# A change to a kernel

A Trainium2 kernel in Tile for eight cores. Each change is traced through the code before it is run; then its result is given, and at the end why.

## The inputs

From the reference program:

~~~python
kernel_name = 'mk_seq_preln_d1_jaxref_r4_a30834'
~~~

The reference program's inputs, by name, type and shape, before any split over the cores:

~~~text
L0_attn_x: bfloat16 [8, 512, 256]
L0_attn_w_aq: bfloat16 [256, 8, 128]
L0_attn_w_ak: bfloat16 [256, 8, 128]
L0_attn_w_av: bfloat16 [256, 8, 128]
L0_attn_w_ao: bfloat16 [8, 128, 256]
L0_ffn_centroids: bfloat16 [8, 256]
L0_ffn_ln_g: bfloat16 [8, 256]
L0_ffn_ln_b: bfloat16 [8, 256]
L0_ffn_w1: bfloat16 [8, 1024, 256]
L0_ffn_b1: bfloat16 [8, 1024]
L0_ffn_w2: bfloat16 [8, 256, 1024]
L0_ffn_b2: bfloat16 [8, 256]
~~~

## The kernel

This version passes the check below.

~~~python
import numpy as np
import ml_dtypes
import concourse.bass as bass
from concourse import mybir
from concourse.masks import make_identity
from concourse.replica_groups import get_cc_xor_peer_info
A = mybir.AluOpType
AF = mybir.ActivationFunctionType
AX = mybir.AxisListType
BF = mybir.dt.bfloat16
F32 = mybir.dt.float32
U32 = mybir.dt.uint32
I16 = mybir.dt.int16
I32 = mybir.dt.int32
ET = mybir.EngineType
PSUM = bass.MemoryType.PSUM
CORES = ("core_a", "core_b", "hbm")
T, D, H, DH, E, F = 512, 256, 8, 128, 8, 1024
NT = T // 128
CAP = 112
EPS = 1e-5
QK_LIMIT = float((60 * DH) ** 2)
def input_shard_spec():
    return {
        "L0_attn_x": (CORES, None, None),
        "L0_ffn_w1": (CORES, None, None),
        "L0_ffn_w2": (CORES, None, None),
    }
def _rope_tables():
    half = DH // 2
    pos = np.arange(T, dtype=np.float32)
    dims = np.arange(half, dtype=np.float32)
    freqs = np.power(np.float32(10000.0), -dims / np.float32(half)).astype(np.float32)
    ang = freqs[:, None] * pos[None, :]
    cos = np.concatenate([np.cos(ang)] * 2, axis=0)
    sin = np.concatenate([np.sin(ang)] * 2, axis=0)
    return np.stack([cos, sin], axis=1).astype(ml_dtypes.bfloat16)
def kernel(tc, ins, outs):
    nc = tc.nc
    V, S, G, PE = nc.vector, nc.scalar, nc.gpsimd, nc.tensor
    groups = [list(range(8))]
    pid = nc.sync.partition_id()
    rope_dram = nc.inline_tensor(_rope_tables(), name="rope_tables")
    with (
        tc.tile_pool(name="const", bufs=1) as cp,
        tc.tile_pool(name="work", bufs=2) as wp,
        tc.tile_pool(name="psum", bufs=2, space=PSUM) as pp,
    ):
        def big(dtype=F32):
            return pp.tile([128, 2, 512], F32, name="big", tag="big", bufs=2)
        def small_ps(shape, dtype=F32):
            if small_tag[0] == "big":
                return pp.tile(shape, dtype, name="sm", tag="big", bufs=2)
            return pp.tile(shape, dtype, name="sm", tag="sm", bufs=4)
        small_tag = ["sm"]
        def load(shape, src, name, tag=None, dtype=BF):
            t = cp.tile(shape, dtype, name=name, tag=tag or name)
            nc.sync.dma_start(out=t[:], in_=src)
            return t
        xin = cp.tile([128, NT, D], BF, name="xin")
        xv = ins["L0_attn_x"][0].rearrange("(n p) d -> p n d", p=128)
        for i in range(2):
            nc.sync.dma_start(out=xin[:, 2 * i:2 * i + 2, :], in_=xv[:, 2 * i:2 * i + 2, :])
        w1n = load([128, 8, D], ins["L0_ffn_w1"][0].rearrange("(n p) d -> p n d", p=128), "w1n")
        wq = load([128, 2, H, DH], ins["L0_attn_w_aq"][:, :, :].rearrange("(n p) h d -> p n h d", p=128), "wq")
        wk = load([128, 2, H, DH], ins["L0_attn_w_ak"][:, :, :].rearrange("(n p) h d -> p n h d", p=128), "wk")
        rows = cp.tile([8, 3 * D + F], BF, name="rows")
        nc.sync.dma_start(out=rows[:, 0:D], in_=ins["L0_ffn_centroids"][:, :])
        nc.sync.dma_start(out=rows[:, D:2 * D], in_=ins["L0_ffn_ln_g"][:, :])
        nc.sync.dma_start(out=rows[:, 2 * D:3 * D], in_=ins["L0_ffn_ln_b"][:, :])
        nc.sync.dma_start(out=rows[:, 3 * D:3 * D + F], in_=ins["L0_ffn_b1"][:, :])
        rope = load([128, 2, T], rope_dram[:, :, :], "rope")
        wv = load([128, 2, H, DH], ins["L0_attn_w_av"][:, :, :].rearrange("(n p) h d -> p n h d", p=128), "wv")
        w2n = load([128, 2, F], ins["L0_ffn_w2"][0].rearrange("(n p) f -> p n f", p=128), "w2n")
        WX = D + 16
        wo = cp.tile([128, H, WX], BF, name="wo")
        nc.sync.dma_start(out=wo[:, :, 0:D], in_=ins["L0_attn_w_ao"][:, :, :].rearrange("h d m -> d h m"))
        b2r = load([8, D], ins["L0_ffn_b2"][:, :], "b2r")
        warm = cp.tile([128, 512], BF, name="warm")
        V.memset(warm[:], 0.0)
        ident = cp.tile([128, 128], BF, name="ident")
        make_identity(nc, ident[:])
        ones = cp.tile([128, 128], BF, name="ones")
        V.memset(ones[:], 1.0)
        mean = cp.tile([128, 128], BF, name="mean")
        V.memset(mean[:], 1.0 / D)
        halves = cp.tile([128, 2], BF, name="halves")
        V.memset(halves[:], 0.0)
        V.memset(halves[0:64, 0:1], 1.0)
        V.memset(halves[64:128, 1:2], 1.0)
        nhalf = cp.tile([128, 4], F32, name="nhalf")
        V.memset(nhalf[:], -0.5)
        eoff = cp.tile([1, E], BF, name="eoff")
        for e in range(E):
            V.memset(eoff[:, e:e + 1], float(e * CAP))
        order = tc.manual_schedule(engines={ET.PE, ET.DVE})
        order.__enter__()
        ps = small_ps([128, 512])
        for i in range(8):
            PE.matmul(ps[:], warm[:, 0:128], warm[:], start=True, stop=True)
        xrT = cp.tile([128, 2, T], BF, name="xrT")
        ps = small_ps([128, 2, T], BF)
        for t in range(NT):
            for d in range(2):
                PE.transpose(ps[:, d, t * 128:(t + 1) * 128], xin[:, t, d * 128:(d + 1) * 128], ident[:])
        S.activation(xrT[:], ps[:], AF.Copy)
        wmine = cp.tile([128, 2, 2048], BF, name="wmine")
        wall = cp.tile([128, 2, E, 2048], BF, name="wall")
        def prep_weights(half):
            for q in range(2):
                ps = small_ps([128, 8, 128], BF)
                for j in range(8):
                    if half == 0:
                        PE.transpose(ps[:, j, :], w1n[:, j, q * 128:(q + 1) * 128], ident[:])
                    else:
                        fb, dh = 4 * q + j // 2, j % 2
                        PE.transpose(ps[:, j, :], w2n[:, dh, fb * 128:(fb + 1) * 128], ident[:])
                dst = wmine[:, half, q * 1024:(q + 1) * 1024].rearrange("p (a b) -> p a b", a=8)
                S.activation(dst, ps[:], AF.Copy)
        xn = cp.tile([128, NT, D], BF, name="xn", tag="t_xn")
        xT = cp.tile([128, 2, T], BF, name="xT")
        wqk = cp.tile([128, 2, 8, 2, 2, 64], BF, name="wqk", tag="wqk")
        psx = small_ps([128, 2, T], BF)
        def split_heads(which, w):
            V.tensor_copy(
                wqk[:, which, :, :, :, :].rearrange("p g c h d -> p g h c d"),
                w[:].rearrange("p m (g h) (c d) -> p (m g) h c d", h=2, c=2),
            )
        if True:
            for i in range(2):
                mv = wp.tile([128, 2, 2], F32, name="mv1", bufs=2)
                for t in range(2):
                    st = wp.tile([128, 6], F32, name="st1", bufs=4)
                    V.bn_stats(st[:], xin[:, 2 * i + t, :])
                    V.bn_aggr(mv[:, t, :], st[:])
                rs = wp.tile([128, 2], F32, name="rs1", bufs=2)
                V.tensor_scalar(rs[:], mv[:, :, 1], EPS, None, A.add)
                G.tensor_tensor(rs[:], rs[:], nhalf[:, 0:2], A.pow)
                if i == 0:
                    mv0, rs0 = mv, rs
            prep_weights(0)
            for i, (mv, rs) in enumerate(((mv0, rs0), (mv, rs))):
                for t in range(2):
                    n = 2 * i + t
                    V.tensor_scalar(xn[:, n, :], xin[:, n, :], mv[:, t, 0:1], rs[:, t:t + 1], A.subtract, A.mult)
                    for d in range(2):
                        PE.transpose(psx[:, d, n * 128:(n + 1) * 128], xn[:, n, d * 128:(d + 1) * 128], ident[:])
            split_heads(0, wq)
            V.tensor_copy(xT[:], psx[:])
            split_heads(1, wk)
        ab = cp.tile([128, 4, 2, 2, T], BF, name="ab", tag="ab")
        raws, sqs, tops = {}, {}, {}
        def project(hp, which):
            ps = big()
            for c in range(2):
                for m in range(2):
                    PE.matmul(
                        ps[:, c, :], wqk[:, which, 4 * m + hp, c, :, :].rearrange("p h d -> p (h d)"), xT[:, m, :],
                        start=(m == 0), stop=(m == 1),
                    )
            raw = wp.tile([128, 2, T], BF, name="raw", bufs=3)
            S.activation(raw[:], ps[:], AF.Copy)
            raws[hp, which] = raw
            sq = wp.tile([128, 2, T], BF, name="sq", bufs=2)
            if hp == 1 or hp + which == 0:
                G.tensor_tensor(sq[:], raw[:], raw[:], A.mult)
            elif hp > 1 and which == 0:
                V.tensor_tensor(sq[:], raw[:], raw[:], A.mult)
            else:
                S.activation(sq[:], ps[:], AF.Square)
            sqs.setdefault(hp, []).append(sq)
        def rotate(hp, which):
            raw = raws[hp, which]
            m1 = wp.tile([128, 2, T], BF, name="m1", bufs=1)
            m2 = wp.tile([128, 2, T], BF, name="m2", bufs=1)
            V.tensor_tensor(m1[:], raw[:], rope[:, 0:1, :].broadcast_to([128, 2, T]), A.mult)
            (G if (hp, which) == (3, 1) else V).tensor_tensor(m2[:], raw[:], rope[:, 1:2, :].broadcast_to([128, 2, T]), A.mult)
            V.tensor_tensor(ab[:, hp, which, 0, :], m1[:, 0, :], m2[:, 1, :], A.subtract)
            V.tensor_tensor(ab[:, hp, which, 1, :], m1[:, 1, :], m2[:, 0, :], A.add)
        vaug = cp.tile([128, NT, H, DH + 1], BF, name="vaug")
        G.memset(vaug[:, :, :, DH:DH + 1], 1.0)
        def project_v(t):
            ps = big()
            for c in range(2):
                for m in range(2):
                    PE.matmul(
                        ps[:, c, :], xT[:, m, t * 128:(t + 1) * 128], wv[:, m, 4 * c:4 * c + 4, :],
                        start=(m == 0), stop=(m == 1),
                    )
            S.activation(vaug[:, t, :, 0:DH], ps[:].rearrange("p a (b c) -> p (a b) c", b=4), AF.Copy)
        place = {0: (0, 0), 1: (1, 0), 2: (2, 0), 3: (1, 384)}
        onrm = cp.tile([128, NT, H, DH], BF, name="onrm", tag="onrm")
        oT = cp.tile([128, H, T], BF, name="oT")
        pts = {}
        ops = {}
        def scores(hp, n):
            width = (512, 512, 256)[n]
            ps = big()
            for j in (j for j in range(4) if place[j][0] == n):
                o = place[j][1]
                w = (4 - j) * 128
                for c in range(2):
                    for h in range(2):
                        rows_ = slice(h * 64, (h + 1) * 64)
                        PE.matmul(
                            ps[:, h, o:o + w], ab[rows_, hp, 1, c, j * 128:(j + 1) * 128],
                            ab[rows_, hp, 0, c, j * 128:T],
                            start=(c == 0), stop=(c == 1),
                        )
            pt = wp.tile([128, 2, width], BF, name=f"pt{n}")
            S.activation(pt[:], ps[:, :, 0:width], AF.Exp, scale=esc[:, hp:hp + 1])
            for j in (j for j in range(4) if place[j][0] == n):
                o = place[j][1]
                G.affine_select(
                    pt[:, :, o:o + 128], pt[:, :, o:o + 128], [[0, 2], [1, 128]], A.is_ge, 0.0,
                    base=0, channel_multiplier=-1,
                )
            pts[hp, n] = pt
        esc = cp.tile([128, 4], F32, name="esc")
        bps = {}
        def bound(hp, which):
            if which == 0:
                bps[hp] = small_ps([128, 2, NT, 2])
            ps = bps[hp]
            if True:
                for t in range(NT):
                    for c in range(2):
                        PE.matmul(
                            ps[:, which, t, :], sqs[hp][which][:, c, t * 128:(t + 1) * 128], halves[:],
                            start=(c == 0), stop=(c == 1),
                        )
            if which == 0:
                return
            top = wp.tile([128, 2, 2], BF, name="top")
            V.tensor_reduce(top[:], ps[:].rearrange("p w t h -> p w h t"), AX.X, A.max)
            tops[hp] = top
        def bound2(hp):
            pt_ = small_ps([2, 2, 128], BF)
            for which in range(2):
                PE.transpose(pt_[:, which, :], tops[hp][:, which, :], ident[:])
            lim = wp.tile([2, 2], F32, name="lim")
            V.tensor_reduce(lim[:], pt_[:], AX.X, A.max)
            bad = wp.tile([2, 1], BF, name="bad")
            V.tensor_scalar(bad[:], lim[:, 0:1], lim[:, 1:2], QK_LIMIT, A.mult, A.is_gt)
            tops[hp] = bad
        def bound3(hp):
            pc = small_ps([128, 1])
            PE.matmul(pc[:], ones[0:2, :], tops[hp][:], start=True, stop=True)
            V.tensor_scalar(esc[:, hp:hp + 1], pc[:], 0.5, 1.0 / DH, A.is_lt, A.mult)
        def av(hp, i):
            ps = small_ps([128, 2, DH + 1])
            for h in range(2):
                for j in range(i + 1):
                    n, o = place[j]
                    o += (i - j) * 128
                    PE.matmul(
                        ps[:, h, :], pts[hp, n][:, h, o:o + 128], vaug[:, j, 2 * hp + h, :],
                        start=(j == 0), stop=(j == i),
                    )
            ops[hp, i] = ps
        def norm(hp, i):
            ps = ops[hp, i]
            rl = wp.tile([128, 2, 1], F32, name="rl", bufs=4)
            V.reciprocal(rl[:], ps[:, :, DH:DH + 1])
            if hp < 2 or i % 2 == 0:
                V.tensor_tensor(
                    onrm[:, i, 2 * hp:2 * hp + 2, :], ps[:, :, 0:DH], rl[:].broadcast_to([128, 2, DH]), A.mult
                )
            else:
                for h in range(2):
                    S.activation(onrm[:, i, 2 * hp + h, :], ps[:, h, 0:DH], AF.Copy, scale=rl[:, h, :])
        flips = {}
        def flip(hp, blocks=range(NT)):
            if hp not in flips:
                flips[hp] = small_ps([128, 2, T], BF)
            for h in range(2):
                for i in blocks:
                    PE.transpose(flips[hp][:, h, i * 128:(i + 1) * 128], onrm[:, i, 2 * hp + h, :], ident[:])
            cols = slice(blocks[0] * 128, (blocks[-1] + 1) * 128)
            if blocks[0] == 2:
                S.activation(oT[:, 2 * hp:2 * hp + 2, cols], flips[hp][:, :, cols], AF.Copy)
            else:
                V.tensor_copy(oT[:, 2 * hp:2 * hp + 2, cols], flips[hp][:, :, cols])
        slotrow = cp.tile([128, T], I16, name="slotrow")
        slotcol = cp.tile([128, E], F32, name="slotcol")
        G.iota(slotcol[:], [[CAP, E]], base=0, channel_multiplier=1, allow_small_or_imprecise_dtypes=True)
        iota = cp.tile([128, E * CAP], I16, name="iota", tag="w2n")
        G.iota(iota[:], [[1, E * CAP]], base=0, channel_multiplier=0)
        iota8 = cp.tile([128, 1, E], F32, name="iota8")
        G.iota(iota8[:, 0, :], [[1, E]], base=0, channel_multiplier=0, allow_small_or_imprecise_dtypes=True)
        upper = cp.tile([128, 128], BF, name="upper")
        G.affine_select(upper[:], ones[:], [[1, 128]], A.is_gt, 0.0, base=0, channel_multiplier=-1)
        cT = cp.tile([128, 2, 16], BF, name="cT")
        colp = cp.tile([128, 12, 8], F32, name="colp")
        woT = cp.tile([128, 2, H, DH], BF, name="woT", tag="wk")
        def columns():
            ps = small_ps([128, 14, 8], BF)
            for c in range(14):
                PE.transpose(ps[:, c, :], rows[:, c * 128:(c + 1) * 128], ident[0:8, 0:8])
            cen = wp.tile([128, 2, E], BF, name="cen", bufs=1)
            V.tensor_copy(cen[:], ps[:, 0:2, :])
            V.tensor_copy(colp[:], ps[:, 2:14, :])
            pc = small_ps([128, 1, E])
            for m in range(2):
                PE.matmul(pc[:, 0, :], mean[:], cen[:, m, :], start=(m == 0), stop=(m == 1))
            cc_ = wp.tile([128, 2, E], F32, name="cc_", bufs=1)
            V.tensor_tensor(cc_[:], cen[:], pc[:].broadcast_to([128, 2, E]), A.subtract)
            V.tensor_copy(cT[:, :, 0:E], cc_[:])
            V.tensor_tensor(cT[:, :, E:2 * E], cc_[:], cT[:, :, 0:E], A.subtract)
        def flip_wo(m):
            ps = small_ps([128, H, DH], BF)
            for h in range(H):
                PE.transpose(ps[:, h, :], wo[:, h, m * 128:(m + 1) * 128], ident[:])
            S.activation(woT[:, m, :, :], ps[:], AF.Copy)
        def project_centroids():
            ps = small_ps([128, H, 8])
            for h in range(H):
                for k in range(4):
                    m, part = k // 2, k % 2
                    PE.matmul(
                        ps[:, h, :], woT[:, m, h, :], cT[:, m, part * 8:(part + 1) * 8], start=(k == 0), stop=(k == 3)
                    )
            V.tensor_copy(wo[:, :, D:D + 8], ps[:])
            V.tensor_tensor(wo[:, :, D + 8:D + 16], ps[:], wo[:, :, D:D + 8], A.subtract)
        def send_weights():
            with tc.collective(replica_groups=groups, shared_outs=[wall[:]], sems=2) as cc:
                incs = [
                    cc.remote_dma_broadcast_einops(
                        wall[:, half, :, :], wmine[:, half, :], remote_sem=cc.sems[half], repeat="R p f -> S p R f"
                    )
                    for half in range(2)
                ]
                for half in range(2):
                    cc.wait_inc(cc.sems[half], incs[half], acquire=[wall[:, half, :, :]])
        def avn(hp, i):
            av(hp, i)
            norm(hp, i)
        order.__exit__(None, None, None)
        project(0, 0)
        project(0, 1)
        rotate(0, 0)
        rotate(0, 1)
        project_v(0)
        project_v(1)
        project(1, 0)
        project(1, 1)
        bound(0, 0)
        bound(0, 1)
        project_v(2)
        rotate(1, 0)
        bound2(0)
        project_v(3)
        bound3(0)
        prep_weights(1)
        send_weights()
        columns()
        scores(0, 0)
        rotate(1, 1)
        scores(0, 1)
        bound(1, 0)
        bound(1, 1)
        project(2, 0)
        bound2(1)
        scores(0, 2)
        project(2, 1)
        bound3(1)
        avn(0, 0)
        avn(0, 1)
        rotate(2, 0)
        scores(1, 0)
        avn(0, 2)
        avn(0, 3)
        rotate(2, 1)
        scores(1, 1)
        bound(2, 0)
        bound(2, 1)
        flip(0)
        scores(1, 2)
        bound2(2)
        project(3, 0)
        project(3, 1)
        bound3(2)
        avn(1, 0)
        avn(1, 1)
        rotate(3, 0)
        scores(2, 0)
        bound(3, 0)
        bound(3, 1)
        avn(1, 2)
        avn(1, 3)
        scores(2, 1)
        bound2(3)
        rotate(3, 1)
        flip_wo(0)
        scores(2, 2)
        flip(1)
        avn(2, 0)
        flip_wo(1)
        avn(2, 1)
        bound3(3)
        scores(3, 0)
        avn(2, 2)
        scores(3, 1)
        avn(2, 3)
        scores(3, 2)
        project_centroids()
        flip(2)
        zn = cp.tile([128, NT, D], BF, name="zn", tag="t_xn")
        base = cp.tile([128, NT, D], F32, name="base", tag="wq")
        onehot = cp.tile([128, NT, E], BF, name="onehot")
        mx = cp.tile([128, NT, 8], F32, name="mx")
        mi = cp.tile([128, NT, 8], U32, name="mi")
        slot = cp.tile([128, NT, 1], F32, name="slot")
        rs2 = cp.tile([128, NT, 2], F32, name="rs2")
        mvs = cp.tile([128, NT, 2], F32, name="mvs")
        idx = cp.tile([128, NT, 1], F32, name="idx")
        pm = cp.tile([128, NT, E * CAP], BF, name="pm", tag="wqk")
        x2 = [big(), big()]
        def x2_ps(t):
            return x2[t // 2][:, t % 2, :]
        def out_proj(t, heads):
            for h in heads:
                PE.matmul(
                    x2_ps(t)[:, 0:WX], oT[:, h, t * 128:(t + 1) * 128], wo[:, h, :], start=(h == 0), stop=(h == H - 1)
                )
            if heads[0] == 0:
                for m in range(2):
                    PE.matmul(
                        x2_ps(t)[:, D:WX], xrT[:, m, t * 128:(t + 1) * 128], cT[:, m, :], start=False, stop=False,
                    )
                PE.matmul(x2_ps(t)[:, 0:D], ident[:], xin[:, t, :], start=False, stop=False)
        poss, affs, idxs, nbs, scs = {}, {}, {}, {}, {}
        def pair(p):
            return slice(2 * p, 2 * p + 2)
        def affinity(p):
            affs[p] = wp.tile([128, 2, 8], F32, name="aff")
            V.tensor_reduce(
                affs[p][:], x2[p][:, :, D:WX].rearrange("p t (x e) -> p t e x", x=2), AX.X, A.add
            )
        def largest(t):
            V.max(mx[:, t, :], affs[t // 2][:, t % 2, :])
        def largest_index(t):
            V.max_index(mi[:, t, :], mx[:, t, :], affs[t // 2][:, t % 2, :])
        def index(p):
            V.tensor_copy(idx[:, pair(p), :], mi[:, pair(p), 0:1])
        def choose(p):
            V.tensor_tensor(
                onehot[:, pair(p), :], iota8[:].broadcast_to([128, 2, E]), idx[:, pair(p), :].broadcast_to([128, 2, E]),
                A.is_equal,
            )
            poss[p] = small_ps([128, 2, E])
            for t in range(2 * p, 2 * p + 2):
                o = poss[p][:, t % 2, :]
                PE.matmul(o, ones[0:1, :], eoff[:], start=True, stop=False)
                for u in range(t):
                    PE.matmul(o, ones[:], onehot[:, u, :], start=False, stop=False)
                PE.matmul(o, upper[:], onehot[:, t, :], start=False, stop=True)
        def spread(t):
            st = wp.tile([128, 6], F32, name="st2", bufs=4)
            V.bn_stats(st[:], x2_ps(t)[:, 0:D])
            return st
        def moments(t, st):
            V.bn_aggr(mvs[:, t, :], st[:])
        def inverse(p):
            r2, mv = rs2[:, pair(p), :], mvs[:, pair(p), :]
            V.tensor_scalar(r2[:, :, 0:1], mv[:, :, 1:2], EPS, None, A.add)
            V.tensor_scalar(r2[:, :, 1:2], mv[:, :, 1:2], 1.0 + EPS, EPS * EPS, A.mult, A.add)
            G.tensor_tensor(
                r2.rearrange("p a b -> p (a b)"), r2.rearrange("p a b -> p (a b)"), nhalf[:, 0:4], A.pow
            )
        def masked(p):
            nbs[p, "junk"] = wp.tile([128, 2, E], F32, name="junk")
            V.tensor_tensor(nbs[p, "junk"][:], poss[p][:], onehot[:, pair(p), :], A.mult)
        def slots(p):
            V.tensor_reduce(slot[:, pair(p), :], nbs[p, "junk"][:], AX.X, A.add)
        def place_tokens(t):
            V.tensor_scalar(pm[:, t, :], iota[:], slot[:, t, :], None, A.is_equal)
        def shift(p):
            nbs[p] = wp.tile([128, 2, 2], F32, name="nb")
            V.scalar_tensor_tensor(
                nbs[p][:], rs2[:, pair(p), :], -1.0, mvs[:, pair(p), 0:1].broadcast_to([128, 2, 2]), A.mult, A.mult
            )
            scs[p] = wp.tile([128, 2, 1], F32, name="sc")
            V.tensor_scalar(scs[p][:], rs2[:, pair(p), 0:1], 1.0, None, A.add)
        def normalise(p):
            for t in range(2 * p, 2 * p + 2):
                S.activation(
                    zn[:, t, :], x2_ps(t)[:, 0:D], AF.Identity, scale=rs2[:, t, 1:2], bias=nbs[p][:, t % 2, 1:2]
                )
        def keep(p):
            for t in range(2 * p, 2 * p + 2):
                S.activation(
                    base[:, t, :], x2_ps(t)[:, 0:D], AF.Identity, scale=scs[p][:, t % 2, :], bias=nbs[p][:, t % 2, 0:1]
                )
        def stay_warm(n):
            ps = small_ps([128, T])
            for i in range(n):
                PE.matmul(ps[:], warm[:, 0:128], warm[:], start=True, stop=True)
        HS = 4 * CAP
        def gather(ps, half, d, ts):
            for t in ts:
                PE.matmul(
                    ps[:, 0:HS], zn[:, t, d * 128:(d + 1) * 128], pm[:, t, half * HS:(half + 1) * HS],
                    start=(t == 0), stop=(t == NT - 1),
                )
        first, last = list(range(H - 2)), [H - 2, H - 1]
        avn(3, 0)
        avn(3, 1)
        avn(3, 2)
        avn(3, 3)
        out_proj(0, first)
        flip(3, [0, 1])
        out_proj(1, first)
        out_proj(0, last)
        out_proj(1, last)
        flip(3, [2, 3])
        out_proj(2, first)
        out_proj(3, first)
        out_proj(2, last)
        out_proj(3, last)
        dve = tc.manual_schedule(engines={ET.DVE, ET.PE})
        dve.__enter__()
        affinity(0)
        s0 = spread(0)
        largest(0)
        largest(1)
        s1 = spread(1)
        largest_index(0)
        largest_index(1)
        moments(0, s0)
        moments(1, s1)
        index(0)
        inverse(0)
        choose(0)
        stay_warm(5)
        affinity(1)
        s2 = spread(2)
        largest(2)
        largest(3)
        masked(0)
        s3 = spread(3)
        slots(0)
        largest_index(2)
        largest_index(3)
        shift(0)
        normalise(0)
        index(1)
        choose(1)
        place_tokens(0)
        moments(2, s2)
        moments(3, s3)
        inverse(1)
        place_tokens(1)
        masked(1)
        slots(1)
        gp = [small_ps([128, 512]) for d in range(2)]
        for d in range(2):
            gather(gp[d], 0, d, range(1))
        stay_warm(2)
        for d in range(2):
            gather(gp[d], 0, d, range(1, 2))
        place_tokens(2)
        shift(1)
        normalise(1)
        place_tokens(3)
        keep(0)
        keep(1)
        for d in range(2):
            gather(gp[d], 0, d, range(2, 3))
        xs = cp.tile([128, 2, E, CAP], BF, name="xs", tag="w1n")
        def gathered(ps, half, d):
            for e4 in range(4):
                e = half * 4 + e4
                src = ps[:, e4 * CAP:(e4 + 1) * CAP]
                if d == 0:
                    S.activation(
                        xs[:, d, e, :], src, AF.Identity, scale=colp[:, d, e:e + 1], bias=colp[:, 2 + d, e:e + 1]
                    )
                else:
                    V.tensor_scalar(
                        xs[:, d, e, :], src, colp[:, d, e:e + 1], colp[:, 2 + d, e:e + 1], A.mult, A.add
                    )
        for d in range(2):
            gather(gp[d], 0, d, [3])
            gathered(gp[d], 0, d)
        alpha = cp.tile([128, NT, 1], F32, name="alpha")
        def gate():
            V.scalar_tensor_tensor(alpha[:], mx[:, :, 0:1], -1.0, rs2[:, :, 0:1], A.mult, A.mult)
            V.tensor_scalar(alpha[:], alpha[:], 80.0, None, A.min)
            S.activation(alpha[:], alpha[:], AF.Exp)
        def gate2():
            V.tensor_scalar(alpha[:], alpha[:], 1.0, None, A.add)
            V.reciprocal(alpha[:], alpha[:])
        gate()
        pc = small_ps([1, E])
        for t in range(NT):
            PE.matmul(pc[:], ones[:, 0:1], onehot[:, t, :], start=(t == 0), stop=(t == NT - 1))
        checks = cp.tile([1, 4], F32, name="checks")
        redo = cp.tile([1, 1], I32, name="redo")
        V.tensor_reduce(checks[:, 0:1], pc[:], AX.X, A.max)
        V.tensor_reduce(checks[:, 1:2], esc[0:1, :], AX.X, A.min)
        V.tensor_scalar(checks[:, 2:3], checks[:, 0:1], CAP + 0.5, None, A.is_gt)
        V.tensor_scalar(checks[:, 3:4], checks[:, 1:2], 0.5 / DH, None, A.is_lt)
        V.tensor_tensor(redo[:], checks[:, 2:3], checks[:, 3:4], A.max)
        gate2()
        dve.__exit__(None, None, None)
        again = nc.values_load(
            redo[0:1, 0:1], engines=[ET.PE, ET.DVE, ET.Activation, ET.Pool], min_val=0, max_val=1
        )
        pmT = cp.tile([128, E, T], BF, name="pmT", tag="onrm")
        ohT = cp.tile([8, T], BF, name="ohT")
        def flip_onehot():
            ps = small_ps([8, T], BF)
            for t in range(NT):
                PE.transpose(ps[:, t * 128:(t + 1) * 128], onehot[:, t, :], ident[:])
            V.tensor_copy(ohT[:], ps[:])
        def place_back():
            part = wp.tile([128, 2, NT], BF, name="part", bufs=1)
            V.tensor_scalar(part[:, 0, :], idx[:, :, 0], float(CAP), None, A.mult)
            V.tensor_tensor(part[:, 1, :], slot[:, :, 0], part[:, 0, :], A.subtract)
            ps = small_ps([128, T])
            for t in range(NT):
                for k in range(2):
                    PE.matmul(
                        ps[:, t * 128:(t + 1) * 128], part[:, k, t:t + 1].broadcast_to([128, 128]), ident[:],
                        start=(k == 0), stop=(k == 1),
                    )
            S.activation(slotrow[:], ps[:], AF.Copy)
            for e in range(E):
                V.tensor_scalar(pmT[0:CAP, e, :], slotrow[0:CAP, :], slotcol[0:CAP, e:e + 1], None, A.is_equal)
        ysb = cp.tile([128, E, D], BF, name="ysb", tag="wv")
        comb = [small_ps([128, 2, D]) for i in range(2)]
        def cview(t):
            return comb[t // 2][:, t % 2, :]
        def expert(e):
            hid = wp.tile([128, 8, 128], BF, name="hid", tag="pt0")
            for part in range(2 if e == E - 1 else 1):
                fbs = range(8) if e < E - 1 else range(4 * part, 4 * part + 4)
                ps = big()
                hps = ps[:].rearrange("p a (b c) -> p (a b) c", b=4)
                for fb in fbs:
                    for d in range(2):
                        PE.matmul(
                            hps[:, fb, 0:CAP], wall[:, 0, e, d * 1024 + fb * 128:d * 1024 + (fb + 1) * 128],
                            xs[:, d, e, :], start=(d == 0), stop=(d == 1),
                        )
                for fb in fbs:
                    b1c = colp[:, 4 + fb, e:e + 1]
                    if (e + part) % 2 == 0:
                        S.activation(hid[:, fb, 0:CAP], hps[:, fb, 0:CAP], AF.Relu, bias=b1c)
                    else:
                        V.tensor_scalar(hid[:, fb, 0:CAP], hps[:, fb, 0:CAP], b1c, 0.0, A.add, A.max)
            return hid
        def expert2(e, hid):
            ps = small_ps([128, D])
            for fb in range(8):
                PE.matmul(
                    ps[0:CAP, :], hid[:, fb, 0:CAP], wall[:, 1, e, fb * 256:(fb + 1) * 256], start=(fb == 0), stop=(fb == 7)
                )
            if e % 2 == 1:
                V.tensor_copy(ysb[0:CAP, e, :], ps[0:CAP, :])
            else:
                S.activation(ysb[0:CAP, e, :], ps[0:CAP, :], AF.Copy)
        def combine(e):
            for t in range(NT):
                PE.matmul(
                    cview(t), pmT[0:CAP, e, t * 128:(t + 1) * 128], ysb[0:CAP, e, :],
                    start=False, stop=(e == E - 1 and t % 2 == 1),
                )
        hid = expert(0)
        place_back()
        flip_onehot()
        for t in range(NT):
            PE.matmul(cview(t), ohT[:, t * 128:(t + 1) * 128], b2r[:], start=(t % 2 == 0), stop=False)
        for e in range(E):
            nxt = expert(e + 1) if e + 1 < E else None
            if e < 2:
                ps = small_ps([128, 512])
                gather(ps, 1, e, range(NT))
                gathered(ps, 1, e)
            if e > 0:
                combine(e - 1)
            expert2(e, hid)
            hid = nxt
        combine(E - 1)
        outb = cp.tile([128, NT, D], BF, name="outb", tag="rope")
        def exact():
            on2 = cp.tile([128, NT, H, DH], BF, name="on2", tag="onrm")
            for h in range(H):
                hp, rows_ = h // 2, slice((h % 2) * 64, (h % 2 + 1) * 64)
                for i in range(NT):
                    w = (i + 1) * 128
                    ps = small_ps([128, T])
                    for c in range(2):
                        PE.matmul(
                            ps[:, 0:w], ab[rows_, hp, 0, c, i * 128:w], ab[rows_, hp, 1, c, 0:w],
                            start=(c == 0), stop=(c == 1),
                        )
                    sc = wp.tile([128, T], F32, name="sc_", tag="m1", bufs=1)
                    V.tensor_copy(sc[:, 0:w], ps[:, 0:w])
                    G.affine_select(
                        sc[:, i * 128:w], sc[:, i * 128:w], [[-1, 128]], A.is_ge, -1e30, base=0, channel_multiplier=1
                    )
                    top = wp.tile([128, 1], F32, name="top2")
                    V.tensor_reduce(top[:], sc[:, 0:w], AX.X, A.max)
                    V.tensor_scalar(top[:], top[:], -1.0 / DH, None, A.mult)
                    pr = wp.tile([128, T], BF, name="pr_", tag="m2", bufs=1)
                    S.activation(pr[:, 0:w], sc[:, 0:w], AF.Exp, scale=1.0 / DH, bias=top[:])
                    pt_ = small_ps([128, NT, 128], BF)
                    for j in range(i + 1):
                        PE.transpose(pt_[:, j, :], pr[:, j * 128:(j + 1) * 128], ident[:])
                    prT = wp.tile([128, NT, 128], BF, name="prT", tag="raw", bufs=3)
                    V.tensor_copy(prT[:, 0:i + 1, :], pt_[:, 0:i + 1, :])
                    po = small_ps([128, DH + 1])
                    for j in range(i + 1):
                        PE.matmul(po[:], prT[:, j, :], vaug[:, j, h, :], start=(j == 0), stop=(j == i))
                    rl = wp.tile([128, 1], F32, name="rl2")
                    V.reciprocal(rl[:], po[:, DH:DH + 1])
                    V.tensor_scalar(on2[:, i, h, :], po[:, 0:DH], rl[:], None, A.mult)
                pt_ = small_ps([128, T], BF)
                for i in range(NT):
                    PE.transpose(pt_[:, i * 128:(i + 1) * 128], on2[:, i, h, :], ident[:])
                V.tensor_copy(oT[:, h, :], pt_[:])
            for t in range(NT):
                if t % 2 == 0:
                    x2[t // 2] = big()
                out_proj(t, range(H - 1))
                out_proj(t, [H - 1])
                if t % 2 == 1:
                    p = t // 2
                    affinity(p)
                    for u in (t - 1, t):
                        largest(u)
                        largest_index(u)
                        moments(u, spread(u))
                    index(p)
                    choose(p)
                    inverse(p)
                    shift(p)
                    normalise(p)
                    keep(p)
            gate()
            gate2()
            flip_onehot()
            pick = wp.tile([128, NT, E], F32, name="pick")
            V.tensor_copy(pick[:], onehot[:])
            acc = cp.tile([128, NT, D], F32, name="acc", tag="w1n")
            for t in range(NT):
                ps = small_ps([128, D])
                PE.matmul(ps[:], ohT[:, t * 128:(t + 1) * 128], b2r[:], start=True, stop=True)
                V.tensor_copy(acc[:, t, :], ps[:])
            for d in range(2):
                pt_ = small_ps([128, T], BF)
                for t in range(NT):
                    PE.transpose(pt_[:, t * 128:(t + 1) * 128], zn[:, t, d * 128:(d + 1) * 128], ident[:])
                V.tensor_copy(xT[:, d, :], pt_[:])
            for e in range(E):
                xe = wp.tile([128, 2, T], BF, name="xe", tag="raw", bufs=3)
                for d in range(2):
                    V.tensor_scalar(
                        xe[:, d, :], xT[:, d, :], colp[:, d, e:e + 1], colp[:, 2 + d, e:e + 1], A.mult, A.add
                    )
                he = cp.tile([128, 8, T], BF, name="he", tag="wqk")
                for fb in range(8):
                    ps = small_ps([128, T])
                    for d in range(2):
                        PE.matmul(
                            ps[:], wall[:, 0, e, d * 1024 + fb * 128:d * 1024 + (fb + 1) * 128], xe[:, d, :],
                            start=(d == 0), stop=(d == 1),
                        )
                    S.activation(he[:, fb, :], ps[:], AF.Relu, bias=colp[:, 4 + fb, e:e + 1])
                for t in range(NT):
                    ps = small_ps([128, D])
                    for fb in range(8):
                        PE.matmul(
                            ps[:], he[:, fb, t * 128:(t + 1) * 128], wall[:, 1, e, fb * 256:(fb + 1) * 256],
                            start=(fb == 0), stop=(fb == 7),
                        )
                    V.scalar_tensor_tensor(acc[:, t, :], ps[:], pick[:, t, e:e + 1], acc[:, t, :], A.mult, A.add)
            for t in range(NT):
                V.scalar_tensor_tensor(base[:, t, :], acc[:, t, :], alpha[:, t, :], base[:, t, :], A.mult, A.add)
            V.memset(alpha[:], 0.0)
        every = cp.tile([128, 8, NT, D], BF, name="every")
        with tc.collective(replica_groups=groups, shared_outs=[every[:]], sems=4) as cc:
            with tc.If(again > 0):
                small_tag[0] = "big"
                exact()
            for t in range(NT):
                V.scalar_tensor_tensor(outb[:, t, :], cview(t), alpha[:, t, :], base[:, t, :], A.mult, A.add)
            for arm in tc.SwitchCoreId([ET.Pool], n=128):
                rank = arm.logical % 8
                home = arm.logical - rank
                if rank > 0:
                    peer = get_cc_xor_peer_info(arm.logical, rank, node_id_4=arm.node_id_4)
                    for t in range(NT):
                        cc.remote_dma(
                            every[:, rank, t, :], outb[:, t, :], remote_sem=cc.sems[t],
                            pid=peer.peer_pid, routing_id=peer.peer_routing_id, dma_engine_mask=peer.peer_dma_mask,
                        )
                else:
                    cc.wait_entry_barrier(synchronizes=[every[:]])
                    for t in range(NT):
                        total = sum(
                            bin(get_cc_xor_peer_info(home + r, r, node_id_4=arm.node_id_4).peer_dma_mask).count("1")
                            for r in range(1, 8)
                        )
                        cc.wait_inc(cc.sems[t], total, acquire=[every[:, :, t, :]])
        ov = outs[0][:, :, :].rearrange("r (n p) d -> p r n d", p=128)
        with tc.If(pid == 0):
            for t in range(NT):
                nc.sync.dma_start(out=ov[:, 0, t, :], in_=outb[:, t, :])
            for t in range(NT):
                nc.sync.dma_start(out=ov[:, 1:8, t, :], in_=every[:, 1:8, t, :])
~~~

## The check

Each version is built for the chip and then run in the instruction-level simulator with its race detector on. The run must end, and the outputs must be finite and agree with the reference within bounds. A version can fail by a data race, a semaphore race, a deadlock, NaN or inf, wrong values, a read of memory that it has not written, or a refusal by the build. The simulator fills memory that was never written with NaN and refuses most reads of bytes that still belong to an earlier tile. Tile gives a tile its slot at its first write; tiles of one tag take their slots in the order in which the code first writes them, while other ready work may be reordered; a deadlock over slots is found when the kernel is built. The race detector takes semaphore waits and drains, with what follows from them, as order. Queue order serves between TensorE's matmuls and transposes, except in the row-tile case below; on another engine it does not order a compute instruction's write after an earlier compute instruction's read, whatever the distance. It also counts as data races, when nothing orders them, two engines on one PSUM bank and 32-partition quadrant, reads included; two matmuls from different row tiles of one tiling mode into one bank and quadrant; and two Pool instructions in which different Q7 cores both read or both write the same 16 partitions, the cores being counted from each operand's start partition. A wait on an engine's compute instruction covers its earlier compute instructions. Most reads of SBUF or PSUM bytes last written under another tensor's name are refused, padding included.

## Change 1, to the kernel above

~~~diff
--- before.py
+++ after.py
@@ -172,9 +172,9 @@
         def rotate(hp, which):
             raw = raws[hp, which]
             m1 = wp.tile([128, 2, T], BF, name="m1", bufs=1)
-            m2 = wp.tile([128, 2, T], BF, name="m2", bufs=1)
+            m2 = wp.tile([128, 2, T], BF, name="m2", bufs=2)
             V.tensor_tensor(m1[:], raw[:], rope[:, 0:1, :].broadcast_to([128, 2, T]), A.mult)
-            (G if (hp, which) == (3, 1) else V).tensor_tensor(m2[:], raw[:], rope[:, 1:2, :].broadcast_to([128, 2, T]), A.mult)
+            (G if hp == 3 else V).tensor_tensor(m2[:], raw[:], rope[:, 1:2, :].broadcast_to([128, 2, T]), A.mult)
             V.tensor_tensor(ab[:, hp, which, 0, :], m1[:, 0, :], m2[:, 1, :], A.subtract)
             V.tensor_tensor(ab[:, hp, which, 1, :], m1[:, 1, :], m2[:, 0, :], A.add)
         vaug = cp.tile([128, NT, H, DH + 1], BF, name="vaug")
@@ -704,7 +704,7 @@
                     top = wp.tile([128, 1], F32, name="top2")
                     V.tensor_reduce(top[:], sc[:, 0:w], AX.X, A.max)
                     V.tensor_scalar(top[:], top[:], -1.0 / DH, None, A.mult)
-                    pr = wp.tile([128, T], BF, name="pr_", tag="m2", bufs=1)
+                    pr = wp.tile([128, T], BF, name="pr_", tag="m2", bufs=2)
                     S.activation(pr[:, 0:w], sc[:, 0:w], AF.Exp, scale=1.0 / DH, bias=top[:])
                     pt_ = small_ps([128, NT, 128], BF)
                     for j in range(i + 1):
~~~

### Trace

1. Hunk by hunk.
   - Hunk 1a: tag `m2` in `rotate` goes from `bufs=1` to `bufs=2`. The tile is [128, 2, 512] bf16, 2048 B per partition.
   - Hunk 1b: the sine product runs on `G` for (3,0) as well as (3,1).
   - Hunk 2: `pr_` in `exact()`, tag `m2`, is also declared `bufs=2`. No PSUM, semaphore or index is touched.

2. Are the declarations of tag `m2` consistent? Only `rotate` and `pr_` use it, and both now say 2. `pr_` needs 1024 B, so the slot stays 2048 B. Consistent.

3. Is there space? The growth is 2048 B, so the total is added in bytes. Const pool, large tags: xin 2048, w1n 4096, wq 4096, wk 4096, rows 3584, rope 2048, wv 4096, w2n 4096, wo 8·272·2 = 4352, b2r 512, warm 1024, ident/ones/mean 768, xrT 2048, wmine 8192, wall 65536, t_xn 2048, xT 2048, wqk 8192, ab 16384, vaug 4·8·129·2 = 8256, onrm 8192, oT 8192, slotrow 1024, ohT 1024, every 16384. These give 182336.
   Small const tiles (upper 256, colp 384, mx, mi, cT, onehot, slotcol, iota8 and the rest, padded to 32 B) add about 1440. Const is about 183776.

4. Work pool: raw 3·2048 = 6144, sq 4096, m1 2048, m2 now 4096, pt0 4096, pt1 4096, pt2 2048, together 26624. The small tags (mv1, st1, rs1, top, lim, bad, rl, cen, cc_, aff, st2, junk, nb, sc, part, top2, rl2, pick), padded and multiplied by their bufs, come to 1600. Work is 28224. The sum is about 212000 B. The Trainium skill gives 224 KiB active less a 16 KiB descriptor scratch on trn2, about 208 KiB = 212992 B. The total fits with roughly 990 B left; before the change about 3 KiB was left. Any further reservation by the builder is not printed, so this remains the tight spot.

5. Is the new Pool operation legal? `raw`, `rope` and `m2` are all SBUF bf16 tiles from partition 0, and `raw` was evacuated by `S.activation(raw[:], ps[:], AF.Copy)`. The Trainium skill bars Pool from PSUM; no operand lies there. The broadcast operand `rope[:, 1:2, :].broadcast_to(...)` has the same form as in the (3,1) call.

6. Trips of `rotate`, in code order: (0,0) takes m2 slot 0, (0,1) slot 1, (1,0) slot 0, (1,1) slot 1, (2,0) slot 0, (2,1) slot 1, (3,0) slot 0 on Pool, (3,1) slot 1 on Pool. Can the Pool write of (3,0) overtake the VectorE reads of (2,0) in slot 0? Those readers are `m1[:, 0, :], m2[:, 1, :], A.subtract` and the `A.add` line. The slot's release depends on all accessors, and Tile emits the wait from Pool on VectorE. Ordered.

7. Do the VectorE readers of (3,0) wait for Pool's write? It is a RAW on a tracked tile, across engines, so a semaphore is generated, as for (3,1). `ab[:, 3, 0]` is then written by VectorE only, and `scores(3, ...)` reads it afterwards.

8. Could two Pool instructions conflict across Q7 cores? All neighbours (`affine_select` on `pt`, the square for hp 1 and for (0,0), both m2 products) start at partition 0 on 128 partitions, so core k keeps partitions 16k to 16k+15 throughout. No mismatch of cores.

9. Could slots form a cycle? m1 stays at one slot: (3,1)'s `m1` waits for (3,0)'s subtract and add, which need (3,0)'s Pool product, which needs only `raw`, `rope` and slot 0. Slot 0 is freed by (2,0), earlier in the code. `raw` has three slots: project (3,0) and (3,1) fill two, and no later projection needs them. The later `manual_schedule` covers DVE and PE after these calls. No edge points backwards.

10. `exact()`: `pr_` of consecutive (h, i) alternates the two slots; each is written by `S.activation(pr[:, 0:w], ...)` and only `0:w` is transposed (j ≤ i, w = (i+1)·128). The bytes read are written under the same name.

11. Values: a bf16 product computed in fp32 and rounded once is the same kind of result on either engine; (3,1) already relied on it.

12. Weighing: no race, cycle, stale read or value change was found. The riskiest new item is the extra 2048 B, closed by the sum of about 212000 against 212992; the riskiest access is Pool's write of `m2` for (3,0), closed by the tracked release of slot 0. The forecast is a pass, with refusal for space as the remaining possibility.

Verdict before the run: it passes the check (chance of passing: 77 in 100).

### Result

The version passed the check.

## Why change 1 passed

A near version was refused by the build:

~~~text
ValueError: Not enough space for pool "work" with 29.5625 kb per partition, max_allocated=0 in MemoryType.SB. There was 28.375 kb per partition left
Pool allocated at kernel.py:56
~~~

From that version to this one:

~~~diff
--- before.py
+++ after.py
@@ -172,8 +172,8 @@
         def rotate(hp, which):
             raw = raws[hp, which]
-            m1 = wp.tile([128, 2, T], BF, name="m1", bufs=2)
+            m1 = wp.tile([128, 2, T], BF, name="m1", bufs=1)
             m2 = wp.tile([128, 2, T], BF, name="m2", bufs=2)
             V.tensor_tensor(m1[:], raw[:], rope[:, 0:1, :].broadcast_to([128, 2, T]), A.mult)
-            (G if (hp, which) == (3, 1) else V).tensor_tensor(m2[:], raw[:], rope[:, 1:2, :].broadcast_to([128, 2, T]), A.mult)
+            (G if hp == 3 else V).tensor_tensor(m2[:], raw[:], rope[:, 1:2, :].broadcast_to([128, 2, T]), A.mult)
             V.tensor_tensor(ab[:, hp, which, 0, :], m1[:, 0, :], m2[:, 1, :], A.subtract)
             V.tensor_tensor(ab[:, hp, which, 1, :], m1[:, 1, :], m2[:, 0, :], A.add)
@@ -697,5 +697,5 @@
                             start=(c == 0), stop=(c == 1),
                         )
-                    sc = wp.tile([128, T], F32, name="sc_", tag="m1", bufs=2)
+                    sc = wp.tile([128, T], F32, name="sc_", tag="m1", bufs=1)
                     V.tensor_copy(sc[:, 0:w], ps[:, 0:w])
                     G.affine_select(
~~~

The place where the change could most easily break is SBUF space. The second `m2` slot adds 2·512·2 = 2048 B per partition. What keeps it legal is that tag `m1` stays at one slot, in `rotate` and in `sc_`.

The near version set both to `bufs=2` while already having `m2` at 2. The build refused it: pool "work" needed 29.5625 kb with 28.375 kb left, 1216 B short. One `m1` slot is 2048 B (`sc_`, 512 fp32, is the same size), so this version needs 27.5625 kb = 28224 B and fits with 832 B spare. The other difference, `G if hp == 3`, takes no space.

The rule is in the message: a pool must fit in what earlier pools leave. The Trainium skill's figure of about 208 KiB gives the same order of size.

The moved product is sound by the code: `raw`, `rope` and `m2` are SBUF tiles from partition 0, so Pool may use them, and the `m2` tile is tracked. Tile therefore orders Pool's write after the earlier VectorE readers of its slot, and the (3,0) subtract and add after Pool's write.

On a chip. No chip run of this version is shown, and a pass in the simulator leaves that open.

The trace in hindsight. The forecast was right, and step 4 decided it. Its work total, 28224 B, is exactly the near version's 29.5625 kb less one 2048 B slot.

Step 4 is false in "roughly 990 B left": the message gives 29056 B for the pool, so 832 B remain. Its const sum of 183776 B, taken from 212992, would leave 29216 B, 160 B more than the build left. Step 12 repeats the same total. The trace did mark an unprinted reservation as open; the result settles that doubt.

Slot numbers in step 6 assume strict alternation, a guess the argument does not need, since the tracked release orders either slot.

To carry over. When a tag gains a slot in a nearly full SBUF pool, add up that pool in bytes with every tag at its largest tile, and leave a margin for space the printed tiles do not account for.
